# A change to a kernel

A Trainium2 kernel in raw Bass. Each change is traced through the code before it is run; then its result is given, and at the end why.

## The inputs

From the reference program:

~~~python
kernel_name = 'mk_prb_d1_jaxref_r2_887869'
_drawn_inputs = setup_inputs
def setup_inputs(seed: int=0):
    np.random.seed(seed)
    _w = jnp.asarray
    def _L0_attn_setup():
        import jax, jax.numpy as jnp
        import numpy as np
        HIDDEN = 1024
        NUM_HEADS = 16
        HEAD_DIM = HIDDEN // NUM_HEADS
        key = jax.random.key(seed)
        ks = jax.random.split(key, 5)
        B, S, H = (2, 1024, HIDDEN)
        qkv_bound = float(np.sqrt(6.0 / (H + 3 * H)))
        out_bound = float(np.sqrt(6.0 / (H + H)))
        return {'x': jax.random.normal(ks[0], (B, S, H), dtype=jnp.float32), 'W_qkv': jax.random.uniform(ks[1], (3 * H, H), minval=-qkv_bound, maxval=qkv_bound, dtype=jnp.float32), 'b_qkv': jnp.zeros((3 * H,), dtype=jnp.float32), 'W_out': jax.random.uniform(ks[2], (H, H), minval=-out_bound, maxval=out_bound, dtype=jnp.float32), 'b_out': jnp.zeros((H,), dtype=jnp.float32)}
    _L0_attn_in = _L0_attn_setup()
    def _L0_ffn_setup():
        import jax, jax.numpy as jnp
        import numpy as np
        FP8 = jnp.float8_e4m3fn
        key = jax.random.key(seed)
        k1, k2 = jax.random.split(key)
        input1 = jax.random.normal(k1, (2, 2048, 1024), dtype=jnp.float32)
        input2 = jax.random.normal(k2, (1024, 1024), dtype=jnp.float32)
        scale = jnp.array(0.5, dtype=jnp.float32)
        scale1 = jnp.array(0.5, dtype=jnp.float32)
        return {'input1': input1, 'input2': input2, 'scale': scale, 'scale1': scale1}
    _L0_ffn_in = _L0_ffn_setup()
    _d = {'L0_attn_x': _L0_attn_in['x'], 'L0_attn_W_qkv': _L0_attn_in['W_qkv'], 'L0_attn_b_qkv': _L0_attn_in['b_qkv'], 'L0_attn_W_out': _L0_attn_in['W_out'], 'L0_attn_b_out': _L0_attn_in['b_out'], 'L0_ffn_input2': _L0_ffn_in['input2'], 'L0_ffn_scale': _L0_ffn_in['scale'], 'L0_ffn_scale1': _L0_ffn_in['scale1']}
    _x0 = _d['L0_attn_x']
    _d['L0_attn_x'] = jax.random.normal(jax.random.fold_in(jax.random.key(seed), 1), (4, 1024, 1024), dtype=_x0.dtype)
    del _x0
    return _d
def setup_inputs(seed=0):
    import zlib
    import numpy as np
    out = dict(_drawn_inputs(seed))
    spreads = {'L0_attn_b_qkv': (0.0, 0.8), 'L0_attn_b_out': (0.0, 2.0)}
    factors = {'L0_attn_W_qkv': 8.0, 'L0_attn_W_out': 8.0}
    for name, (base, spread) in spreads.items():
        noise = np.random.default_rng([zlib.crc32(name.encode()), seed]).standard_normal(out[name].shape)
        drawn = base * np.exp(spread * noise) if base else spread * noise
        out[name] = jnp.asarray(drawn.astype(out[name].dtype))
    for name, factor in factors.items():
        out[name] = (out[name] * factor).astype(out[name].dtype)
    return out
~~~

## The kernel

This version passes the check below. Parts that the changes do not touch are left out, as marked.

~~~python
import concourse.bass as bass
from concourse import mybir
from contextlib import ExitStack
B, S, H = 4, 1024, 1024
HEADS, D = 16, 64
PAIRS = HEADS // 2
T = 128
NT = S // T
CH = 512
VW = 2 * D + 2
ST_UNITS = [
    [(0, 0, 512)],
    [(1, 128, 384), (3, 384, 128)],
    [(2, 256, 256), (6, 768, 256)],
    [(0, 512, 512)], [(1, 512, 512)], [(2, 512, 512)], [(3, 512, 512)],
    [(4, 512, 512)],
    [(5, 640, 384), (7, 896, 128)],
]
MAX_UNITS = [
    [(0, 0, 128), (2, 0, 384)],
    [(1, 0, 256), (5, 512, 256)],
    [(3, 0, 512)],
    [(4, 0, 512)],
    [(4, 512, 128), (6, 512, 384)],
    [(5, 0, 512)],
    [(6, 0, 512)],
    [(7, 0, 512)],
    [(7, 512, 512)],
]
NU = len(ST_UNITS)
SEGS = 4
def block_at(kb, qt):
    for u, parts in enumerate(ST_UNITS):
        off = 0
        for k, q0, w in parts:
            if k == kb and q0 <= qt * T < q0 + w:
                return u, off + qt * T - q0
            off += w
    raise ValueError((kb, qt))
def pair_steps(with_next, with_x):
    plan = []
    def spread(steps, start, every):
        plan.extend((start + i * every, step) for i, step in enumerate(steps))
    spread([("max", 1, u) for u in range(NU)], 2, 3)
    spread([("mt", 1, 0), ("mr", 1, 0)], 32, 5)
    spread([("st", 0, u) for u in range(NU)], 4, 4.5)
    spread([("pv", 0, 0), ("pv", 0, 1)], 22, 5)
    spread([("pv", 0, 2), ("pv", 0, 3)], 49, 4)
    spread([("st", 1, u) for u in range(NU)], 46, 4.4)
    spread([("pv", 1, 0), ("pv", 1, 1)], 68, 5)
    spread([("pv", 1, 2), ("pv", 1, 3)], 93, 4)
    spread([("ot", t, 0) for t in range(0, NT, 2)], 98, 0.5)
    if with_next:
        spread([("proj", n, s) for n in range(4) for s in range(SEGS)], 0, 3.6)
        spread([("max", 2, u) for u in range(NU)], 74, 2.3)
        spread([("mt", 2, 0), ("mr", 2, 0)], 96, 3)
    if with_x:
        x_at = 30 if with_next else 4
        spread([("xs", 0, 0), ("xn", 0, 0)], x_at, 8)
        spread([("xf", 0, 0), ("xf", 1, 0)], x_at + 20, 5)
        spread([("xm", 0, 0)], x_at + 28, 0)
        spread([("xb", 0, 0)], x_at + 64, 0)
    return [step for _, step in sorted(plan)]
def first_steps():
    out = [("ffn", t, half) for t in range(NT) for half in range(2)]
    v = [("v", t, half) for t in range(NT) for half in range(2)]
    out += v[:5] + [("proj", n, s) for n in range(4) for s in range(SEGS)]
    v = v[5:]
    mx = [("max", 2, u) for u in range(NU)] + [("mt", 2, 0)]
    out.append(v.pop(0))
    while v or mx:
        if v:
            out.append(v.pop(0))
        if mx:
            out.append(mx.pop(0))
    return out + [("mr", 2, 0)]
def is_unit(step):
    kind = step[0]
    return kind in ("max", "mt", "ot", "xf", "xb", "ffn", "v")
def has_hi(step):
    return is_unit(step) and step[0] not in ("max", "xb", "ffn")
def units(steps):
    return sum(map(is_unit, steps))
def his(steps):
    return sum(map(has_hi, steps))
W_ORDER = [24 + i for i in range(NT)] + [8 * g + p for p in range(PAIRS) for g in range(3)]
W_PRO, HI_PRO = 1 + 3 * NT + 2 * len(W_ORDER), 2 * NT + 2 * len(W_ORDER)
class Count:
    def __init__(self, f, out_units, with_x):
        self.first = f(first_steps())
        self.pair = f(pair_steps(True, with_x))
        self.last = f(pair_steps(False, with_x))
        self.at_out = self.first + (PAIRS - 1) * self.pair + self.last
        self.all = self.at_out + out_units
U = [Count(units, 2 * NT, x) for x in (False, True)]
HI = [Count(his, 0, x) for x in (False, True)]
assert U[0].pair % 3 == 0 and U[1].pair % 3 == 0 and U[1].all % 3 == 0
SHIFT = 32768.0
NEG = -1.0e30
def block_kernel(nc, x, w_qkv, b_qkv, w_out, b_out, w2, scale, scale1, out):
    fp32, f16, bf16 = mybir.dt.float32, mybir.dt.float16, mybir.dt.bfloat16
    u32 = mybir.dt.uint32
    ALU = mybir.AluOpType
    ACT = mybir.ActivationFunctionType
    AX = mybir.AxisListType
    w_d = nc.dram_tensor("w_split", (4 * NT, T, 2 * NT * T), f16, kind="Internal").ap()
    w2_d = nc.dram_tensor("w2_quantised", (NT, T, H), bf16, kind="Internal").ap()
    xs_d = nc.dram_tensor("x_split", (B * NT, T, 2 * NT * T), f16, kind="Internal").ap()
    xq_d = nc.dram_tensor("x_quantised", (B * NT, T, NT * T), bf16, kind="Internal").ap()
    y_d = nc.dram_tensor("ffn_part", (B * NT, T, H), fp32, kind="Internal").ap()
# ... lines 111 to 113 left out
    with ctx:
        def sem(name):
            return ctx.enter_context(nc.semaphore(name))
        def small(name, shape, dt):
            return ctx.enter_context(nc.sbuf_tensor(name, shape, dt))
        xs_r = small("xs_region", [T, 8192], fp32)
        v_r = small("v_region", [T, NT * HEADS * VW // 2], fp32)
        w_r = small("wqk_region", [T, 4096], fp32)
        s_r = small("stack_region", [T, 8192], fp32)
        p_r = small("p_region", [T, NU * CH], fp32)
        o_r = small("ot_region", [T, 8192], fp32)
        wo_r = small("wo_region", [T, 8192], fp32)
# ... lines 126 to 136 left out
        bias = small("biases", [T, 3, NT], fp32)
        sc = small("scalars", [T, 104], fp32)
        def tiles16(region, dt=f16):
            return region.bitcast(dt).rearrange("p (g l k f) -> p g l k f", l=2, k=NT, f=T)
        xs = tiles16(xs_r[:, :])
        WV = tiles16(o_r[:, :])
        WO = tiles16(wo_r[:, :])
        wqk = tiles16(w_r[:, :])
        V = v_r[:, :].bitcast(f16).rearrange("p (t h w) -> p t h w", t=NT, h=HEADS)
        w2q = w_r[:, :].bitcast(bf16).rearrange("p (k n) -> p k n", k=NT)
        P = p_r[:, :].bitcast(f16).rearrange("p (u l q) -> p u l q", u=NU, l=2)
        xq = p_r[:, 0:4096].bitcast(bf16).rearrange("p (t k f) -> p t k f", t=NT, k=NT)
        OT = o_r[:, :].bitcast(f16).rearrange("p (l g t) -> p l g t", l=2, g=PAIRS)
        stk = s_r[:, :].bitcast(f16).rearrange("p (r w t) -> p r w t", r=2, w=8)
        QA = [[stk[:, r, 2 * h, :] for h in range(2)] for r in range(2)]
        QB = [[stk[:, r, 2 * h + 1, :] for h in range(2)] for r in range(2)]
        KA = [[stk[:, r, 4 + h, :] for h in range(2)] for r in range(2)]
        KB = [[stk[:, r, 6 + h, :] for h in range(2)] for r in range(2)]
# ... lines 155 to 163 left out
        qk32 = [wo_r[:, 7168 + CH * i:7168 + CH * (i + 1)] for i in range(2)]
        raw = [reg[:, 1024 * i:1024 * i + 1024] for reg in (xs_r, v_r, s_r, o_r) for i in range(NT)]
        w2t, w2y, w2m, w2q32 = (w_r[:, 1024 * i:1024 * i + 1024] for i in range(4))
        w2b = w_r[:, 0:512].bitcast(bf16)
        wst = tiles16(p_r[:, 0:4096])
        col = {}
        def s_(name, n=1):
            if name not in col:
                col[name] = (sum(w for _, w in col.values()), n)
            a, w = col[name]
            return sc[:, a:a + w]
        WK = [ctx.enter_context(nc.psum_tensor(f"work{i}", [T, CH], fp32)) for i in range(3)]
        ST = [ctx.enter_context(nc.psum_tensor(f"scores{i}", [T, CH], fp32)) for i in range(3)]
        PV = ctx.enter_context(nc.psum_tensor("pv", [T, CH], fp32))
        PJ = ctx.enter_context(nc.psum_tensor("proj", [T, CH], fp32))
        work_full = sem("work_full")
        work_hi = sem("work_hi")
        work_free = sem("work_free")
# ... lines 182 to 188 left out
        pj_free = sem("pj_free")
# ... lines 190 to 193 left out
        stage_dma = [sem(f"stage_dma{i}") for i in range(2)]
# ... lines 195 to 203 left out
        wv_dma, wo_dma, w2q_dma = sem("wv_dma"), sem("wo_dma"), sem("w2q_dma")
        bout_dma = sem("bout_dma")
        raw_dma = [sem(f"raw_dma{i}") for i in range(NT)]
        misc_dma = sem("misc_dma")
        w2_dma = sem("w2_dma")
        w2_st = sem("w2_st")
        w_st = [sem(f"w_st{i}") for i in range(4)]
# ... lines 211 to 218 left out
        q_y, q_m, q_done = sem("q_y"), sem("q_m"), sem("q_done")
        w2_y, w2_m, w2_done = sem("w2_y"), sem("w2_m"), sem("w2_done")
# ... lines 221 to 223 left out
            def __init__(self, eng, s):
                self.eng, self.s, self.base, self.n = eng, s, 0, 0
            def step(self, ins):
                ins.then_inc(self.s, 1)
                self.n += 1
                self.eng.wait_ge(self.s, self.base + self.n)
        def until(eng, s, value):
            eng.wait_ge(s, value)
            eng.sem_inc(held, 1)
        def at(i):
            return slice(i, i + 1) if isinstance(i, int) else bass.ds(i, 1)
        def batches(eng, body):
            with eng.Fori(0, B - 1) as b:
                body(b, True)
            body(B - 1, False)
        def pairs(eng, body):
            with eng.Fori(0, PAIRS // 2 - 1) as j:
                for r in range(2):
                    body(2 * j + r, r, j, True, True)
            body(PAIRS - 2, 0, PAIRS // 2 - 1, True, False)
            body(PAIRS - 1, 1, PAIRS // 2 - 1, False, False)
        block = ctx.enter_context(nc.Block())
        @block.sync
        def _(sp):
# ... lines 248 to 250 left out
            def load_x(k, slot):
                sp.dma_start(xt[slot], x_t[k, :, :]).then_inc(x_dma[slot], 16)
            def store_x(k, free):
                until(sp, work_free, free)
                sp.dma_start(xs_d[k, :, :], wo_r[:, 5632:6656].bitcast(f16)).then_inc(xs_st, 16)
                sp.dma_start(xq_d[k, :, :], xqs).then_inc(xq_st, 16)
            load_x(0, 0)
            for t in range(NT):
                if t < NT - 1:
                    load_x(t + 1, (t + 1) % 2)
                if t == 0:
                    sp.dma_start(w2t, w2[0:T, :]).then_inc(w2_dma, 16)
                store_x(t, 3 + 1 + 3 * (t + 1))
            for i, w in enumerate(W_ORDER):
                if i % 4 == 3:
                    t = i // 4
                    sp.wait_ge(w2_done, t + 1)
                    sp.dma_start(w2_d[t, :, :], w2b).then_inc(w2_st, 16)
                    if t < NT - 1:
                        sp.wait_ge(w2_st, 16 * (t + 1))
                        sp.dma_start(w2t, w2[(t + 1) * T:(t + 2) * T, :]).then_inc(w2_dma, 16)
                sp.wait_ge(work_free, 3 + 1 + 3 * NT + 2 * (i + 1))
                sp.dma_start(w_d[w, :, :], p_r[:, 1024 * (i % 4):1024 * (i % 4) + 1024].bitcast(f16))\
                  .then_inc(w_st[i % 4], 16)
            sp.wait_ge(w2_st, 16 * NT)
            for q in w_st:
                sp.wait_ge(q, 16 * len(W_ORDER) // 4)
            def load_batch(b):
                until(sp, xs_st, (b + 1) * NT * 16)
                until(sp, xq_st, (b + 1) * NT * 16)
                sp.dma_start(xs_r[:, :].bitcast(f16).rearrange("p (t n) -> p t n", t=NT),
                             xs_d[bass.ds(b * NT, NT), :, :].rearrange("t p n -> p t n")).then_inc(xs_dma, 16)
            def load_quantised(b):
                sp.dma_start(p_r[:, 0:4096].bitcast(bf16).rearrange("p (t n) -> p t n", t=NT),
                             xq_d[bass.ds(b * NT, NT), :, :].rearrange("t p n -> p t n")).then_inc(xq_dma, 16)
                sp.dma_start(w2q, w2_d.rearrange("k p n -> p k n")).then_inc(w2q_dma, 16)
                sp.dma_start(bout, b_out.rearrange("(a n) -> a n", a=1).to_broadcast((T, H)))\
                  .then_inc(bout_dma, 16)
                for t in range(2):
                    sp.dma_start(xr[t], x_t[b * NT + t, :, :]).then_inc(xr_dma[t], 16)
            def load_pair(p, slot):
                for i in range(2):
                    sp.dma_start(w_r[:, 2048 * slot + 1024 * i:2048 * slot + 1024 * i + 1024].bitcast(f16),
                                 w_d[p + NT * i, :, :]).then_inc(w_dma[slot], 16)
            def stacks(n, r, gp):
                s, c = n % 2, slice((n % 2) * CH, (n % 2) * CH + CH)
                until(sp, pj_lo, 2 + gp * 4 + n + 1)
                for h in range(2):
                    rows = slice(D * h, D * h + D)
                    hi, lo = stage[rows, s, 0, :], stage[rows, s, 1, :]
                    if n < 2:
                        todo = [(stk[0:D, r, 2 * h:2 * h + 2, c], stage[rows, s, :, :]), (QA[r][h][D:T, c], hi)]
                    else:
                        todo = [(stk[0:D, r, 4 + h:8:2, c], stage[rows, s, 0:1, :].to_broadcast((D, 2, CH))),
                                (KA[r][h][D:T, c], lo)]
                    for dst, src in todo:
                        sp.dma_start(dst, src).then_inc(stage_dma[s], 16)
            sp.wait_ge(work_full, W_PRO)
            load_batch(0)
            load_quantised(0)
            def batch(b, with_x):
                n = U[with_x]
                base = b * U[1].all + W_PRO
                until(sp, work_full, base)
                sp.dma_start(o_r[:, :].bitcast(f16).rearrange("p (g n) -> p g n", g=NT),
                             w_d[2 * NT:3 * NT, :, :].rearrange("g p n -> p g n")).then_inc(wv_dma, 16)
                if with_x:
                    load_x((b + 1) * NT, 0)
                u = 0
                for step in first_steps():
                    kind, a, c = step
                    u += is_unit(step)
                    if kind == "ffn":
                        until(sp, work_free, base + 3 + u)
                        sp.dma_start(y_d[b * NT + a, :, c * CH:(c + 1) * CH], yst[c]).then_inc(y_st[c], 16)
                        if c == 1 and a + 2 < NT:
                            sp.dma_start(xr[a % 2], x_t[b * NT + a + 2, :, :]).then_inc(xr_dma[a % 2], 16)
                        if a == NT - 1 and c == 1:
                            load_pair(0, 0)
                            load_pair(1, 1)
                    elif kind == "proj" and c == SEGS - 1:
# ... lines 332 to 334 left out
                def pair(p, r, turn, with_next, more):
# ... lines 336 to 342 left out
                    for step in pair_steps(with_next, with_x):
# ... lines 344 to 348 left out
                        elif kind == "xb":
                            store_x((b + 1) * NT + p, k)
                            if not with_next:
                                load_batch(b + 1)
                                load_w_out()
                    if not with_next and not with_x:
                        load_w_out()
                def load_w_out():
                    sp.dma_start(wo_r[:, :].bitcast(f16).rearrange("p (g n) -> p g n", g=NT),
                                 w_d[3 * NT:4 * NT, :, :].rearrange("g p n -> p g n")).then_inc(wo_dma, 16)
                pairs(sp, pair)
                until(sp, st_full, 1 + (b + 1) * PAIRS * 2 * NU)
                for t in range(2):
                    sp.dma_start(yt[t], y_d[b * NT + t, :, :]).then_inc(y_dma[t], 16)
                if with_x:
                    until(sp, pv_full, 4 + (b + 1) * PAIRS * 8)
                    load_quantised(b + 1)
                for t in range(NT):
                    until(sp, work_free, base + 3 + n.at_out + 2 * (t + 1))
                    sp.dma_start(out_t[b * NT + t, :, :], yt[t % 2]).then_inc(out_st[t % 2], 16)
                    if t + 2 < NT:
# ... lines 370 to 375 left out
        def _(pe):
# ... lines 377 to 380 left out
            def x_rows(g, slot, bank, k):
                pe.wait_ge(xn_ready, k + 1)
                for i in range(4):
                    ins = pe.transpose(bank[:, i * T:(i + 1) * T],
                                       xt[slot][:, (4 * g + i) * T:(4 * g + i + 1) * T], ident[:, :])
                ins.then_inc(work_full, 1)
            def x_quantised(bank, k):
                pe.wait_ge(q_done, k + 1)
                tb = bank[:, :].bitcast(bf16)
                for i in range(NT):
                    ins = pe.transpose(tb[:, i * T:(i + 1) * T], xqt[:, i * T:(i + 1) * T], identb[:, :])
                ins.then_inc(work_full, 1)
# ... lines 393 to 409 left out
            def split_product(bank, n, stationary, moving, lo=0, hi=None):
                for k in range(lo, n if hi is None else hi):
                    for i, (a, b) in enumerate(((0, 0), (0, 1), (1, 0))):
                        ins = pe.matmul(bank[:, :], stationary(a, k), moving(b, k),
                                        start=(k == 0 and i == 0), stop=(k == n - 1 and i == 2))
                return ins
            def batch(b, with_x):
                nu = U[with_x]
                base = b * U[1].all + W_PRO
                def proj(n, seg, s, gp):
                    kind, c = n // 2, n % 2
                    if seg == 0:
                        pe.wait_ge(pj_free, gp * 4 + n + 1)
                    ins = split_product(PJ, NT, lambda l, k: wqk[:, 2 * s + kind, l, k, :],
                                        lambda l, k: xs[:, 4 * c:4 * c + 4, l, k, :],
                                        seg * NT // SEGS, (seg + 1) * NT // SEGS)
                    if seg == SEGS - 1:
                        ins.then_inc(pj_full, 1)
                def maxima(h, u, r, bank, free):
                    pe.wait_ge(work_free, free)
                    off = 0
                    for qt, k, w in MAX_UNITS[u]:
                        ins = pe.matmul(bank[:, off:off + w], QA[r][h][:, qt * T:(qt + 1) * T],
                                        KA[r][h][:, k:k + w], start=True, stop=True)
                        if k <= qt * T < k + w:
                            d = off + qt * T - k
                            ins = pe.matmul(bank[:, d:d + T], identb[:, :], maskb[:, :],
                                            start=False, stop=True, skip_group_check=True)
                        off += w
                    ins.then_inc(work_full, 1)
                def max_transpose(h, bank, free, ready):
                    pe.wait_ge(work_free, free)
                    pe.wait_ge(m_ready, ready)
                    pe.transpose(bank[0:NT, 0:T], m_neg[:, h, :], ident[:, :]).then_inc(work_full, 1)
                u = 0
                for step in first_steps():
# ... lines 446 to 448 left out
                    if kind == "ffn":
# ... lines 450 to 453 left out
                        for k in range(NT):
                            ins = pe.matmul(bank[:, :], xq[:, a, k, :], w2q[:, k, c * CH:(c + 1) * CH],
                                            start=(k == 0), stop=(k == NT - 1))
                        ins.then_inc(work_full, 1)
                    elif kind == "v":
                        if a == 0 and c == 0:
                            pe.wait_ge(wv_dma, (b + 1) * 16)
                            pe.wait_ge(xs_dma, (b + 1) * 16)
                        pe.wait_ge(work_free, free)
                        split_product(bank, NT, lambda l, k: xs[:, a, l, k, :],
                                      lambda l, k: WV[:, 4 * c:4 * c + 4, l, k, :]).then_inc(work_full, 1)
                    elif kind == "proj":
                        if a == 0 and c == 0:
                            pe.wait_ge(w_dma[0], b * PAIRS * 16 + 32)
                        proj(a, c, 0, b * PAIRS)
                    elif kind == "max":
                        if c == 0:
                            for s in range(2):
                                pe.wait_ge(stage_dma[s], 64 + (b * PAIRS + 1) * 128)
                        maxima(0, c, 0, bank, free)
                    elif kind == "mt":
                        max_transpose(0, bank, free, b * HEADS + 1)
                    u += is_unit(step)
                def pair(p, r, turn, with_next, more):
                    gp = b * PAIRS + p
                    u = 0
                    for step in pair_steps(with_next, with_x):
# ... lines 481 to 518 left out
                        elif kind == "proj":
                            if a == 0 and c == 0:
                                pe.wait_ge(w_dma[1 - r], (b * (PAIRS // 2) + turn + r + 1) * 32)
                            proj(a, c, 1 - r, gp + 1)
                        elif kind == "max":
                            if a == 2 and c == 0:
                                for s in range(2):
                                    pe.wait_ge(stage_dma[s], 64 + (gp + 2) * 128)
                            maxima(a % 2, c, r if a == 1 else 1 - r, bank, free)
                        elif kind == "mt":
                            max_transpose(a % 2, bank, free, gp * 2 + a + 1)
                        elif kind == "xf":
                            pe.wait_ge(work_free, free)
                            x_rows(a, r, bank, (b + 1) * NT + p)
                        elif kind == "xb":
# ... lines 534 to 545 left out
                for t in range(NT):
                    for half in range(2):
                        u = nu.at_out + 2 * t + half
                        pe.wait_ge(work_free, base + u + 1)
                        split_product(WK[(W_PRO + u) % 3], PAIRS,
                                      lambda l, k: OT[:, l, k, t * T:(t + 1) * T],
                                      lambda l, k: WO[:, 4 * half:4 * half + 4, l, k, :]).then_inc(work_full, 1)
            batches(pe, batch)
        @block.scalar
        def _(act):
            for i in range(NT):
                for g, src in enumerate((w_qkv[0:H, :], w_qkv[H:2 * H, :], w_qkv[2 * H:3 * H, :], w_out)):
                    act.dma_start(raw[NT * g + i], src[i * T:(i + 1) * T, :]).then_inc(raw_dma[i], 16)
            def x_scaled(k, slot):
                act.wait_ge(xn_ready, k + 1)
                if not (isinstance(k, int) and k == 0):
                    act.wait_ge(q_done, k)
                act.activation(qy, xt[slot], ACT.Copy, scale=s_("scale_x")).then_inc(q_y, 1)
            def x_hi(k, g, bank, full):
                act.wait_ge(work_full, full)
                if g == 0 and not (isinstance(k, int) and k == 0):
                    act.wait_ge(xs_st, k * 16)
                act.activation(xst[:, 0, 4 * g:4 * g + 4, :], bank[:, :].rearrange("p (k f) -> p k f", k=4),
                               ACT.Copy).then_inc(work_hi, 1)
# ... lines 570 to 575 left out
            act.wait_ge(sc_ready, 2)
            for i, w in enumerate(W_ORDER):
                m = w // NT
                if i % 4 == 0:
                    t = i // 4
                    act.wait_ge(w2_dma, 16 * (t + 1))
                    act.activation(w2y, w2t, ACT.Copy, scale=s_("scale1")).then_inc(w2_y, 1)
                for g in range(2):
                    n = 1 + 3 * NT + 2 * i + g
                    act.wait_ge(work_full, n + 1)
                    if i >= 4:
                        act.wait_ge(w_st[i % 4], 16 * (i // 4))
                    act.activation(wst[:, i % 4, 0, 4 * g:4 * g + 4, :],
                                   WK[n % 3][:, :].rearrange("p (k f) -> p k f", k=4), ACT.Copy,
                                   scale=s_("w_s", 4)[:, m:m + 1]).then_inc(work_hi, 1)
            def rows_to_stack(h, r, k):
                until(act, work_free, k)
                for part in range(2):
                    act.dma_start(QB[r][h][D + part:D + part + 1, :], m_hl[:, h, part, :]).then_inc(m_dma[h], 16)
# ... lines 595 to 597 left out
                def proj(n, gp):
                    s = n % 2
                    until(act, stage_dma[s], 64 + gp * 128 + (n // 2) * 64)
                    act.wait_ge(pj_free, 1 + gp * 4 + n + 1)
                    act.activation(stage[:, s, 0, :], qk32[s], ACT.Copy).then_inc(pj_hi, 1)
                def max_rows(h, full, bank, gp):
                    act.wait_ge(work_full, full)
                    act.wait_ge(m_dma[h], 32 + gp * 32)
                    act.activation(m_hl[:, h, 0, :], bank[0:NT, 0:T], ACT.Copy, scale=1.0 / SHIFT)\
                       .then_inc(work_hi, 1)
# ... lines 608 to 666 left out
        def _(v):
            me = Chain(v, dve)
            def rounding(y, m, done):
                me.step(v.tensor_scalar(m.bitcast(u32), y.bitcast(u32), 0x7F800000, None, ALU.bitwise_and))
                v.tensor_scalar(m, m, 2.0 ** -6, 1.5 * 2.0 ** 20, ALU.max, ALU.mult).then_inc(done, 1)
            X_CHAIN = 4
            def x_statistics(k, turn, slot):
                a, stats = xt[slot], s_("stats", 12)
                v.wait_ge(x_dma[slot], 16 * (turn + 1))
                v.bn_stats(stats[:, 0:6], a[:, 0:CH])
                me.step(v.bn_stats(stats[:, 6:12], a[:, CH:H]))
                v.sem_inc(held, 1)
                me.step(v.bn_aggr(s_("mv", 2), stats))
                v.tensor_scalar(s_("var"), s_("mv", 2)[:, 1:2], 1e-5, None, ALU.add).then_inc(var_ready, 1)
            def x_normalised(k, slot):
                v.wait_ge(rstd_ready, k + 1)
                me.step(v.tensor_scalar(s_("rs10"), s_("rstd"), 2.0 ** 10, None, ALU.mult))
                v.tensor_scalar(xt[slot], xt[slot], s_("mv", 2)[:, 0:1], s_("rs10"), ALU.subtract, ALU.mult)\
                 .then_inc(xn_ready, 1)
            def x_rounding(k):
                v.wait_ge(q_y, k + 1)
                rounding(qy, qm, q_m)
            def x_lo(g, bank, hi_n):
                v.wait_ge(work_hi, hi_n)
                hi, lo = (xst[:, l, 4 * g:4 * g + 4, :] for l in range(2))
                v.tensor_tensor(lo, bank[:, :].rearrange("p (k f) -> p k f", k=4), hi, ALU.subtract)\
                 .then_inc(work_free, 1)
            def x_quantised(k, bank, full):
                v.wait_ge(work_full, full)
                if not (isinstance(k, int) and k == 0):
                    v.wait_ge(xq_st, k * 16)
                v.tensor_copy(xqs, bank[:, :].bitcast(bf16)).then_inc(work_free, 1)
# ... lines 699 to 717 left out
            rmx = s_("rmx", 4 * NT)
            def raw_maxima(t, g):
                if g == 0:
                    v.wait_ge(raw_dma[t], 64)
                return v.tensor_reduce(rmx[:, NT * g + t:NT * g + t + 1], raw[NT * g + t], AX.X, ALU.max,
                                       apply_absolute_value=True)
            for t in range(NT):
                x_statistics(t, t // 2, t % 2)
                if t >= 1:
                    raw_maxima(t - 1, 0)
                x_normalised(t, t % 2)
                if t >= 1:
                    n = 1 + 3 * (t - 1) + 2
                    x_quantised(t - 1, WK[n % 3], n + 1)
                    raw_maxima(t - 1, 1)
                x_rounding(t)
                for g in range(2):
                    n = 1 + 3 * t + g
# ... lines 736 to 753 left out
            def power(dst, src, e):
                return v.tensor_scalar(dst.bitcast(u32), src.bitcast(u32), -1.0, float((254 + e) << 23),
                                       ALU.mult, ALU.add)
# ... lines 757 to 770 left out
            me.step(v.reciprocal(e2, s_("scale1")))
            v.tensor_tensor(s_("c_f"), e1, e2, ALU.mult).then_inc(sc_ready, 1)
            for i, w in enumerate(W_ORDER):
                m = w // NT
                if i % 4 == 0:
                    v.wait_ge(w2_y, i // 4 + 1)
                    rounding(w2y, w2m, w2_m)
                for g2 in range(2):
                    n = 1 + 3 * NT + 2 * i + g2
# ... lines 780 to 789 left out
            def batch(b, with_x):
# ... lines 791 to 793 left out
                def proj(n, gp, p):
                    v.wait_ge(pj_full, gp * 4 + n + 1)
                    v.wait_ge(pj_lo, gp * 4 + n + 1)
                    v.tensor_scalar(qk32[n % 2], PJ[:, :], s_("c_q") if n < 2 else s_("c_k"),
                                    bias[:, n // 2, at(p)], ALU.mult, ALU.add).then_inc(pj_free, 1)
                def maxima(h, u, bank, full):
                    v.wait_ge(work_full, full)
                    off = 0
                    for qt, k, w in MAX_UNITS[u]:
                        ins = v.tensor_reduce(m_part[:, h, qt, k // CH:k // CH + 1],
                                              bank[:, off:off + w], AX.X, ALU.max)
                        off += w
                    ins.then_inc(work_free, 1)
                    if u == NU - 1:
                        v.wait_ge(work_free, full + 3)
                        v.tensor_reduce(m_neg[:, h, :], m_part[:, h, :, :], AX.X, ALU.max,
                                        negate=True).then_inc(m_ready, 1)
                def max_rows(h, bank, hi_n):
                    v.wait_ge(work_hi, hi_n)
                    v.scalar_tensor_tensor(out=m_hl[:, h, 1, :], in0=bank[0:NT, 0:T],
                                           scalar=1.0 / SHIFT, in1=m_hl[:, h, 0, :],
                                           op0=ALU.mult, op1=ALU.subtract).then_inc(work_free, 1)
# ... lines 816 to 899 left out
        def _(g):
# ... lines 901 to 913 left out
            Q_CHAIN = 3
            def quantise(k, ready, done, y, m, q, dst):
                g.wait_ge(ready, k + 1)
                me.step(g.tensor_tensor(y, y, m, ALU.add))
                me.step(g.tensor_tensor(q, y, m, ALU.subtract))
                g.sem_inc(held, 1)
                me.step(g.tensor_scalar(y, q, 2.0 ** 119 * 1.125, 0.0, ALU.mult, ALU.mult))
                g.tensor_tensor(dst, q, y, ALU.add).then_inc(done, 1)
            def x_rstd(k):
                g.wait_ge(var_ready, k + 1)
                g.tensor_tensor(s_("rstd"), s_("var"), s_("half"), ALU.pow).then_inc(rstd_ready, 1)
            x_rstd(0)
            for t in range(NT):
                if t >= 1:
                    g.wait_ge(work_full, 1 + 3 * t)
                quantise(t, q_m, q_done, qy, qm, qq, xqt)
                if t + 1 < NT:
                    x_rstd(t + 1)
            g.wait_ge(mx_ready, 1)
            g.partition_all_reduce(s_("g", 7), s_("mx", 7), T, bass.bass_isa.ReduceOp.max).then_inc(gmax, 1)
            for t in range(NT):
                quantise(t, w2_m, w2_done, w2y, w2m, w2q32, w2b)
            chain0 = me.n
            def batch(b, with_x):
                nu = U[with_x]
                base = b * U[1].all + W_PRO
                g.wait_ge(bout_dma, (b + 1) * 16)
                for t in range(NT):
                    g.wait_ge(xr_dma[t % 2], b * 64 + 16 * (t // 2 + 1))
                    g.tensor_tensor(xr[t % 2], xr[t % 2], bout, ALU.add).then_inc(xb_ready, 1)
                def proj(n, gp):
                    g.wait_ge(pj_hi, gp * 4 + n + 1)
                    g.tensor_tensor(stage[:, n % 2, 1, :], qk32[n % 2], stage[:, n % 2, 0, :],
                                    ALU.subtract).then_inc(pj_lo, 1)
                for kind, a, c in first_steps():
                    if kind == "proj" and c == SEGS - 1:
                        proj(a, b * PAIRS)
                def pair(p, r, turn, with_next, more):
                    gp = b * PAIRS + p
                    me.base, me.n = chain0 + (b * NT + p) * Q_CHAIN, 0
                    for kind, a, c in pair_steps(with_next, with_x):
                        if kind == "proj" and c == SEGS - 1:
                            proj(a, gp + 1)
                        if kind == "pv":
                            n = a * 4 + c
                            g.wait_ge(pv_free, 1 + gp * 8 + n + 1)
                            if n == 0:
                                g.wait_ge(work_full, base + nu.first + p * nu.pair)
                            dst = ost[:, 2 * c:2 * c + 2, a * D:(a + 1) * D]
                            g.tensor_tensor(dst, pv_num[:, n % 2, :, :],
                                            pv_rec[:, n % 2, :, :].to_broadcast((T, 2, D)),
                                            ALU.mult).then_inc(o_done, 1)
                        elif kind == "xs":
                            x_rstd((b + 1) * NT + p)
                        elif kind == "xm":
                            g.wait_ge(work_full, base + nu.first + p * nu.pair)
                            quantise((b + 1) * NT + p, q_m, q_done, qy, qm, qq, xqt)
                pairs(g, pair)
            batches(g, batch)
_INS = ['L0_attn_x', 'L0_attn_W_qkv', 'L0_attn_b_qkv', 'L0_attn_W_out', 'L0_attn_b_out',
        'L0_ffn_input2', 'L0_ffn_scale', 'L0_ffn_scale1']
_OUTS = [((B, S, H), 'float32')]
def kernel(**inputs):
# ... lines 977 to 982 left out
    for name in _INS:
# ... lines 984 to 987 left out
        args.append(nc.dram_tensor(f"in_{name}_dram", a.shape, _mybir.dt.from_np(a.dtype), kind="ExternalInput").ap())
    for i, (shape, dtype) in enumerate(_OUTS):
        dt = _mybir.dt.from_np(_np.dtype(dtype))
        args.append(nc.dram_tensor(f"out_{i}_dram", shape, dt, kind="ExternalOutput").ap())
# ... lines 992 to 996 left out
~~~

## The check

Each version is built for the chip and then run in the instruction-level simulator with its race detector on. The run must end, and the outputs must be finite and agree with the reference within bounds. A version can fail by a data race, a semaphore race, a deadlock, NaN or inf, wrong values, a read of memory that it has not written, or a refusal by the build. The simulator fills memory that was never written with NaN and refuses most reads of bytes that still belong to an earlier tile.

## Change 1, to the kernel above

~~~diff
--- before.py
+++ after.py
@@ -18,15 +18,17 @@
 ]
 MAX_UNITS = [
     [(0, 0, 128), (2, 0, 384)],
-    [(1, 0, 256), (5, 512, 256)],
     [(3, 0, 512)],
     [(4, 0, 512)],
-    [(4, 512, 128), (6, 512, 384)],
     [(5, 0, 512)],
     [(6, 0, 512)],
     [(7, 0, 512)],
+    [(1, 0, 256), (5, 512, 256)],
+    [(4, 512, 128), (6, 512, 384)],
     [(7, 512, 512)],
 ]
+PROJ_UNITS = [(1, 0), (0, 0), (0, 1), (1, 1)]
+MAX_NEEDS = {0: [(0, 64), (1, 64)], 2: [(0, 128)], 6: [(1, 128)]}
 NU = len(ST_UNITS)
 SEGS = 4
 def block_at(kb, qt):
@@ -43,23 +45,24 @@
         plan.extend((start + i * every, step) for i, step in enumerate(steps))
     spread([("max", 1, u) for u in range(NU)], 2, 3)
     spread([("mt", 1, 0), ("mr", 1, 0)], 32, 5)
-    spread([("st", 0, u) for u in range(NU)], 4, 4.5)
+    spread([("st", 0, u) for u in range(NU)], 5, 4.4)
     spread([("pv", 0, 0), ("pv", 0, 1)], 22, 5)
-    spread([("pv", 0, 2), ("pv", 0, 3)], 49, 4)
-    spread([("st", 1, u) for u in range(NU)], 46, 4.4)
-    spread([("pv", 1, 0), ("pv", 1, 1)], 68, 5)
-    spread([("pv", 1, 2), ("pv", 1, 3)], 93, 4)
-    spread([("ot", t, 0) for t in range(0, NT, 2)], 98, 0.5)
+    spread([("pv", 0, 2), ("pv", 0, 3)], 50, 5)
+    spread([("st", 1, u) for u in range(NU)], 47, 4.4)
+    spread([("pv", 1, 0), ("pv", 1, 1)], 71, 6)
+    spread([("pv", 1, 2), ("pv", 1, 3)], 94, 3)
+    spread([("ot", t, 0) for t in range(0, NT, 2)], 98, 0.7)
     if with_next:
-        spread([("proj", n, s) for n in range(4) for s in range(SEGS)], 0, 3.6)
-        spread([("max", 2, u) for u in range(NU)], 74, 2.3)
-        spread([("mt", 2, 0), ("mr", 2, 0)], 96, 3)
+        spread([("proj", n, s) for n in range(4) for s in range(SEGS)], 0, 4.2)
+        spread([("max", 2, u) for u in range(6)], 66, 2.8)
+        spread([("max", 2, u) for u in range(6, NU)], 84, 2.5)
+        spread([("mt", 2, 0), ("mr", 2, 0)], 95, 3)
     if with_x:
         x_at = 30 if with_next else 4
         spread([("xs", 0, 0), ("xn", 0, 0)], x_at, 8)
         spread([("xf", 0, 0), ("xf", 1, 0)], x_at + 20, 5)
-        spread([("xm", 0, 0)], x_at + 28, 0)
-        spread([("xb", 0, 0)], x_at + 64, 0)
+        spread([("xm", 0, 0)], x_at + (32 if with_next else 16), 0)
+        spread([("xb", 0, 0)], x_at + (64 if with_next else 40), 0)
     return [step for _, step in sorted(plan)]
 def first_steps():
     out = [("ffn", t, half) for t in range(NT) for half in range(2)]
@@ -83,7 +86,8 @@
     return sum(map(is_unit, steps))
 def his(steps):
     return sum(map(has_hi, steps))
-W_ORDER = [24 + i for i in range(NT)] + [8 * g + p for p in range(PAIRS) for g in range(3)]
+W_ORDER = [NT * m + i for m in (0, 2, 3, 1) for i in range(NT)]
+W2_EVERY = 3
 W_PRO, HI_PRO = 1 + 3 * NT + 2 * len(W_ORDER), 2 * NT + 2 * len(W_ORDER)
 class Count:
     def __init__(self, f, out_units, with_x):
@@ -164,8 +168,8 @@
         qk32 = [wo_r[:, 7168 + CH * i:7168 + CH * (i + 1)] for i in range(2)]
         raw = [reg[:, 1024 * i:1024 * i + 1024] for reg in (xs_r, v_r, s_r, o_r) for i in range(NT)]
         w2t, w2y, w2m, w2q32 = (w_r[:, 1024 * i:1024 * i + 1024] for i in range(4))
-        w2b = w_r[:, 0:512].bitcast(bf16)
-        wst = tiles16(p_r[:, 0:4096])
+        w2b = p_r[:, 4096:4608].bitcast(bf16)
+        wst = tiles16(wo_r[:, 0:4096])
         col = {}
         def s_(name, n=1):
             if name not in col:
@@ -254,27 +258,21 @@
                 until(sp, work_free, free)
                 sp.dma_start(xs_d[k, :, :], wo_r[:, 5632:6656].bitcast(f16)).then_inc(xs_st, 16)
                 sp.dma_start(xq_d[k, :, :], xqs).then_inc(xq_st, 16)
+            def load_raw(i):
+                for g, src in enumerate((w_qkv[0:H, :], w_qkv[H:2 * H, :], w_qkv[2 * H:3 * H, :], w_out)):
+                    sp.dma_start(raw[NT * g + i], src[i * T:(i + 1) * T, :]).then_inc(raw_dma[i], 16)
             load_x(0, 0)
+            load_x(1, 1)
+            load_raw(0)
+            load_raw(1)
             for t in range(NT):
-                if t < NT - 1:
+                if 1 <= t < NT - 1:
                     load_x(t + 1, (t + 1) % 2)
+                if t + 2 < NT:
+                    load_raw(t + 2)
                 if t == 0:
                     sp.dma_start(w2t, w2[0:T, :]).then_inc(w2_dma, 16)
                 store_x(t, 3 + 1 + 3 * (t + 1))
-            for i, w in enumerate(W_ORDER):
-                if i % 4 == 3:
-                    t = i // 4
-                    sp.wait_ge(w2_done, t + 1)
-                    sp.dma_start(w2_d[t, :, :], w2b).then_inc(w2_st, 16)
-                    if t < NT - 1:
-                        sp.wait_ge(w2_st, 16 * (t + 1))
-                        sp.dma_start(w2t, w2[(t + 1) * T:(t + 2) * T, :]).then_inc(w2_dma, 16)
-                sp.wait_ge(work_free, 3 + 1 + 3 * NT + 2 * (i + 1))
-                sp.dma_start(w_d[w, :, :], p_r[:, 1024 * (i % 4):1024 * (i % 4) + 1024].bitcast(f16))\
-                  .then_inc(w_st[i % 4], 16)
-            sp.wait_ge(w2_st, 16 * NT)
-            for q in w_st:
-                sp.wait_ge(q, 16 * len(W_ORDER) // 4)
             def load_batch(b):
                 until(sp, xs_st, (b + 1) * NT * 16)
                 until(sp, xq_st, (b + 1) * NT * 16)
@@ -283,9 +281,12 @@
             def load_quantised(b):
                 sp.dma_start(p_r[:, 0:4096].bitcast(bf16).rearrange("p (t n) -> p t n", t=NT),
                              xq_d[bass.ds(b * NT, NT), :, :].rearrange("t p n -> p t n")).then_inc(xq_dma, 16)
+            def load_w2():
                 sp.dma_start(w2q, w2_d.rearrange("k p n -> p k n")).then_inc(w2q_dma, 16)
+            def load_b_out():
                 sp.dma_start(bout, b_out.rearrange("(a n) -> a n", a=1).to_broadcast((T, H)))\
                   .then_inc(bout_dma, 16)
+            def load_xr(b):
                 for t in range(2):
                     sp.dma_start(xr[t], x_t[b * NT + t, :, :]).then_inc(xr_dma[t], 16)
             def load_pair(p, slot):
@@ -293,27 +294,46 @@
                     sp.dma_start(w_r[:, 2048 * slot + 1024 * i:2048 * slot + 1024 * i + 1024].bitcast(f16),
                                  w_d[p + NT * i, :, :]).then_inc(w_dma[slot], 16)
             def stacks(n, r, gp):
-                s, c = n % 2, slice((n % 2) * CH, (n % 2) * CH + CH)
+                kind, half = PROJ_UNITS[n]
+                s, c = n % 2, slice(half * CH, half * CH + CH)
                 until(sp, pj_lo, 2 + gp * 4 + n + 1)
                 for h in range(2):
                     rows = slice(D * h, D * h + D)
                     hi, lo = stage[rows, s, 0, :], stage[rows, s, 1, :]
-                    if n < 2:
+                    if kind == 0:
                         todo = [(stk[0:D, r, 2 * h:2 * h + 2, c], stage[rows, s, :, :]), (QA[r][h][D:T, c], hi)]
                     else:
                         todo = [(stk[0:D, r, 4 + h:8:2, c], stage[rows, s, 0:1, :].to_broadcast((D, 2, CH))),
                                 (KA[r][h][D:T, c], lo)]
                     for dst, src in todo:
                         sp.dma_start(dst, src).then_inc(stage_dma[s], 16)
-            sp.wait_ge(work_full, W_PRO)
-            load_batch(0)
-            load_quantised(0)
+            for i, w in enumerate(W_ORDER):
+                if i % W2_EVERY == W2_EVERY - 1 and i // W2_EVERY < NT:
+                    t = i // W2_EVERY
+                    if t < NT - 1:
+                        sp.wait_ge(w2_y, t + 1)
+                        sp.dma_start(w2t, w2[(t + 1) * T:(t + 2) * T, :]).then_inc(w2_dma, 16)
+                    sp.wait_ge(w2_done, t + 1)
+                    sp.dma_start(w2_d[t, :, :], w2b).then_inc(w2_st, 16)
+                sp.wait_ge(work_free, 3 + 1 + 3 * NT + 2 * (i + 1))
+                sp.dma_start(w_d[w, :, :], wo_r[:, 1024 * (i % 4):1024 * (i % 4) + 1024].bitcast(f16))\
+                  .then_inc(w_st[i % 4], 16)
+                if i == NT - 1:
+                    load_batch(0)
+                    load_quantised(0)
+                if i == 2 * NT - 1:
+                    load_b_out()
+                    load_xr(0)
+                if i == W2_EVERY * NT:
+                    sp.wait_ge(w2_st, 16 * NT)
+                    load_w2()
+            for q in w_st:
+                sp.wait_ge(q, 16 * len(W_ORDER) // 4)
             def batch(b, with_x):
                 n = U[with_x]
                 base = b * U[1].all + W_PRO
                 until(sp, work_full, base)
-                sp.dma_start(o_r[:, :].bitcast(f16).rearrange("p (g n) -> p g n", g=NT),
-                             w_d[2 * NT:3 * NT, :, :].rearrange("g p n -> p g n")).then_inc(wv_dma, 16)
+                wv_rows = o_r[:, :].bitcast(f16).rearrange("p (g n) -> p g n", g=NT)
                 if with_x:
                     load_x((b + 1) * NT, 0)
                 u = 0
@@ -325,6 +345,10 @@
                         sp.dma_start(y_d[b * NT + a, :, c * CH:(c + 1) * CH], yst[c]).then_inc(y_st[c], 16)
                         if c == 1 and a + 2 < NT:
                             sp.dma_start(xr[a % 2], x_t[b * NT + a + 2, :, :]).then_inc(xr_dma[a % 2], 16)
+                        if c == 1 and a < NT // 2:
+                            sp.dma_start(wv_rows[:, 2 * a:2 * a + 2, :],
+                                         w_d[2 * NT + 2 * a:2 * NT + 2 * a + 2, :, :].rearrange("g p n -> p g n"))\
+                              .then_inc(wv_dma, 16)
                         if a == NT - 1 and c == 1:
                             load_pair(0, 0)
                             load_pair(1, 1)
@@ -349,8 +373,8 @@
                         elif kind == "xb":
                             store_x((b + 1) * NT + p, k)
                             if not with_next:
+                                load_w_out()
                                 load_batch(b + 1)
-                                load_w_out()
                     if not with_next and not with_x:
                         load_w_out()
                 def load_w_out():
@@ -363,6 +387,9 @@
                 if with_x:
                     until(sp, pv_full, 4 + (b + 1) * PAIRS * 8)
                     load_quantised(b + 1)
+                    load_w2()
+                    load_b_out()
+                    load_xr(b + 1)
                 for t in range(NT):
                     until(sp, work_free, base + 3 + n.at_out + 2 * (t + 1))
                     sp.dma_start(out_t[b * NT + t, :, :], yt[t % 2]).then_inc(out_st[t % 2], 16)
@@ -417,7 +444,7 @@
                 nu = U[with_x]
                 base = b * U[1].all + W_PRO
                 def proj(n, seg, s, gp):
-                    kind, c = n // 2, n % 2
+                    kind, c = PROJ_UNITS[n]
                     if seg == 0:
                         pe.wait_ge(pj_free, gp * 4 + n + 1)
                     ins = split_product(PJ, NT, lambda l, k: wqk[:, 2 * s + kind, l, k, :],
@@ -457,7 +484,7 @@
                         ins.then_inc(work_full, 1)
                     elif kind == "v":
                         if a == 0 and c == 0:
-                            pe.wait_ge(wv_dma, (b + 1) * 16)
+                            pe.wait_ge(wv_dma, (b + 1) * 64)
                             pe.wait_ge(xs_dma, (b + 1) * 16)
                         pe.wait_ge(work_free, free)
                         split_product(bank, NT, lambda l, k: xs[:, a, l, k, :],
@@ -467,9 +494,8 @@
                             pe.wait_ge(w_dma[0], b * PAIRS * 16 + 32)
                         proj(a, c, 0, b * PAIRS)
                     elif kind == "max":
-                        if c == 0:
-                            for s in range(2):
-                                pe.wait_ge(stage_dma[s], 64 + (b * PAIRS + 1) * 128)
+                        for s, count in MAX_NEEDS.get(c, []):
+                            pe.wait_ge(stage_dma[s], 64 + b * PAIRS * 128 + count)
                         maxima(0, c, 0, bank, free)
                     elif kind == "mt":
                         max_transpose(0, bank, free, b * HEADS + 1)
@@ -521,9 +547,9 @@
                                 pe.wait_ge(w_dma[1 - r], (b * (PAIRS // 2) + turn + r + 1) * 32)
                             proj(a, c, 1 - r, gp + 1)
                         elif kind == "max":
-                            if a == 2 and c == 0:
-                                for s in range(2):
-                                    pe.wait_ge(stage_dma[s], 64 + (gp + 2) * 128)
+                            if a == 2:
+                                for s, count in MAX_NEEDS.get(c, []):
+                                    pe.wait_ge(stage_dma[s], 64 + (gp + 1) * 128 + count)
                             maxima(a % 2, c, r if a == 1 else 1 - r, bank, free)
                         elif kind == "mt":
                             max_transpose(a % 2, bank, free, gp * 2 + a + 1)
@@ -553,9 +579,6 @@
             batches(pe, batch)
         @block.scalar
         def _(act):
-            for i in range(NT):
-                for g, src in enumerate((w_qkv[0:H, :], w_qkv[H:2 * H, :], w_qkv[2 * H:3 * H, :], w_out)):
-                    act.dma_start(raw[NT * g + i], src[i * T:(i + 1) * T, :]).then_inc(raw_dma[i], 16)
             def x_scaled(k, slot):
                 act.wait_ge(xn_ready, k + 1)
                 if not (isinstance(k, int) and k == 0):
@@ -576,9 +599,11 @@
             act.wait_ge(sc_ready, 2)
             for i, w in enumerate(W_ORDER):
                 m = w // NT
-                if i % 4 == 0:
-                    t = i // 4
+                if i % W2_EVERY == 0 and i // W2_EVERY < NT:
+                    t = i // W2_EVERY
                     act.wait_ge(w2_dma, 16 * (t + 1))
+                    if t >= 1:
+                        act.wait_ge(w2_done, t)
                     act.activation(w2y, w2t, ACT.Copy, scale=s_("scale1")).then_inc(w2_y, 1)
                 for g in range(2):
                     n = 1 + 3 * NT + 2 * i + g
@@ -721,14 +746,15 @@
                     v.wait_ge(raw_dma[t], 64)
                 return v.tensor_reduce(rmx[:, NT * g + t:NT * g + t + 1], raw[NT * g + t], AX.X, ALU.max,
                                        apply_absolute_value=True)
+            x_statistics(0, 0, 0)
             for t in range(NT):
-                x_statistics(t, t // 2, t % 2)
-                if t >= 1:
-                    raw_maxima(t - 1, 0)
                 x_normalised(t, t % 2)
+                if t + 1 < NT:
+                    x_statistics(t + 1, (t + 1) // 2, (t + 1) % 2)
                 if t >= 1:
                     n = 1 + 3 * (t - 1) + 2
                     x_quantised(t - 1, WK[n % 3], n + 1)
+                    raw_maxima(t - 1, 0)
                     raw_maxima(t - 1, 1)
                 x_rounding(t)
                 for g in range(2):
@@ -772,8 +798,8 @@
             v.tensor_tensor(s_("c_f"), e1, e2, ALU.mult).then_inc(sc_ready, 1)
             for i, w in enumerate(W_ORDER):
                 m = w // NT
-                if i % 4 == 0:
-                    v.wait_ge(w2_y, i // 4 + 1)
+                if i % W2_EVERY == 1 and i // W2_EVERY < NT:
+                    v.wait_ge(w2_y, i // W2_EVERY + 1)
                     rounding(w2y, w2m, w2_m)
                 for g2 in range(2):
                     n = 1 + 3 * NT + 2 * i + g2
@@ -794,8 +820,9 @@
                 def proj(n, gp, p):
                     v.wait_ge(pj_full, gp * 4 + n + 1)
                     v.wait_ge(pj_lo, gp * 4 + n + 1)
-                    v.tensor_scalar(qk32[n % 2], PJ[:, :], s_("c_q") if n < 2 else s_("c_k"),
-                                    bias[:, n // 2, at(p)], ALU.mult, ALU.add).then_inc(pj_free, 1)
+                    kind = PROJ_UNITS[n][0]
+                    v.tensor_scalar(qk32[n % 2], PJ[:, :], s_(("c_q", "c_k")[kind]),
+                                    bias[:, kind, at(p)], ALU.mult, ALU.add).then_inc(pj_free, 1)
                 def maxima(h, u, bank, full):
                     v.wait_ge(work_full, full)
                     off = 0
@@ -924,14 +951,16 @@
                 g.tensor_tensor(s_("rstd"), s_("var"), s_("half"), ALU.pow).then_inc(rstd_ready, 1)
             x_rstd(0)
             for t in range(NT):
+                if t + 1 < NT:
+                    x_rstd(t + 1)
                 if t >= 1:
                     g.wait_ge(work_full, 1 + 3 * t)
                 quantise(t, q_m, q_done, qy, qm, qq, xqt)
-                if t + 1 < NT:
-                    x_rstd(t + 1)
             g.wait_ge(mx_ready, 1)
             g.partition_all_reduce(s_("g", 7), s_("mx", 7), T, bass.bass_isa.ReduceOp.max).then_inc(gmax, 1)
             for t in range(NT):
+                if t >= 1:
+                    g.wait_ge(w2_st, 16 * t)
                 quantise(t, w2_m, w2_done, w2y, w2m, w2q32, w2b)
             chain0 = me.n
             def batch(b, with_x):
~~~

### Trace

1. The hunks in order.
 - `MAX_UNITS` is reordered; `PROJ_UNITS` and `MAX_NEEDS` are new.
 - `pair_steps` gets new positions; the "max 2" list is split 6 + 3.
 - `W_ORDER` becomes m = 0, 2, 3, 1; `W2_EVERY = 3`.
 - `w2b` moves to `p_r[:, 4096:4608]`, `wst` to `wo_r[:, 0:4096]`.
 - SP: `load_raw` arrives from the scalar queue, `load_x(1, 1)` is hoisted, the W store loop moves after `stacks` with early loads, and `load_quantised` is split.
 - SP batch: WV is loaded in four pieces (`wv_dma`); `load_w_out` is moved.
 - PE: `PROJ_UNITS`, `wv_dma` 64, `MAX_NEEDS`.
 - ACT: raw loads removed, W2 pacing changed, a `w2_done` wait added.
 - DVE: the prologue x loop is reordered; W2 rounding moves to i % 3 == 1; `proj` goes by kind.
 - GpSimd: `x_rstd(t + 1)` comes before `quantise(t)`; a `w2_st` wait is added.

2. `MAX_NEEDS` and `PROJ_UNITS`. The new stage order is n=0: K half 0, n=1: Q half 0, n=2: Q half 1, n=3: K half 1. Each n sends 2 heads × 2 DMAs × 16 = 64 on `stage_dma[n % 2]`. Units 0 and 1 use q tiles 0, 2, 3 with K below 512, so n=0 and n=1 suffice: (0, 64), (1, 64). Units 2 to 5 are q 4, 5, 6, 7 with k below 512, so Q half 1 (n=2, slot 0) at 128 is enough. Units 6 to 8 use k from 512, so n=3, slot 1 at 128. The unit with `(1, 0, 256), (5, 512, 256)` is index 6, as needed. This holds.

3. The `wv_dma` count. Four pieces for a = 0 to 3, each +16, make 64 per batch; PE waits for `(b + 1) * 64`. The row slices 0:2, 2:4, 4:6, 6:8 cover all eight groups.

4. W2 pacing. ACT at i=0 writes `w2y` and signals `w2_y` 1; DVE at i=1 rounds it; GpSimd quantises into `w2b`; SP at i=2 waits `w2_y` 1, reloads `w2t`, waits `w2_done` 1 and stores. ACT at i=3 waits `w2_dma` 32 and `w2_done` 1. In the middle, t=4, ACT at i=12 waits `w2_dma` 80, issued by SP at i=11. Last, t=7: ACT i=21, DVE i=22, SP i=23. Is `w2b` overwritten under its store? GpSimd waits `w2_st` 16·t before `quantise(t)`, which closes that, and it also keeps one store at a time on that semaphore. `load_w2` at i=24 waits for 128, after all users of `w_r` are done.

5. Early loads by SP. At i=7, m=0 (raw in `xs_r`) has been freed through `work_free`, so `load_batch(0)` overwrites dead bytes. At i=15, m=2 (`s_r`) is free; where `bout` and `xr` lie is left out. Does the new `wst` meet x buffers in `wo_r`? The places of `xt`, `qy` and `qm` are also left out. ACT's writes wait for `work_full` values past all x units of the prologue, and SP waits for every `w_st` before the batch, so a meeting with x traffic is ordered as far as printed.

6. DVE prologue hazards. In the new order `x_normalised(t)` is followed by `x_statistics(t + 1)`, whose `bn_aggr` overwrites `mv`. Between them the second `bn_stats` is stepped through the `dve` semaphore; the Trainium skill's PSUM page calls the VectorE queue strict FIFO, so the read of `mv` precedes the overwrite. `rstd` is rewritten only after `var_ready` t+2, raised after the stepped `rs10` read. The data is safe.

7. The waits of the same hunk. Can `x_statistics(t + 1)` always get its tile? It begins with `v.wait_ge(x_dma[slot], 16 * (turn + 1))`.
 - t=0: `x_statistics(1, 0, 1)` waits `x_dma[1]` 16. `load_x(1, 1)` is issued up front, so this is met. DVE goes on to `x_rounding(0)` and the two lo units of tile 0 (n = 1, 2).
 - t=1: `x_normalised(1, 1)`, then `x_statistics(2, 1, 0)` waits `x_dma[0]` >= 32. The second load on slot 0 is `load_x(2, 0)`, which SP issues at its t=1 under `if 1 <= t < NT - 1`.

8. What SP does before that. At t=0 it skips `load_x`, issues `load_raw(2)` and `w2t`, then enters `store_x(0, 3 + 1 + 3 * 1)`, whose first line is `until(sp, work_free, free)`: a blocking `wait_ge(work_free, 7)`. `load_x(2, 0)` stands after it in SP's program.

9. Who brings `work_free` to 7? Is the offset of 3 an initial credit? Later waits agree: a bank is taken for unit n at `n + 1` (`pe.wait_ge(work_free, base + u + 1)`), and unit n is known freed at 3 + n + 1, so three credits stand for three banks. The value 7 is therefore units 0, 1, 2 and 3 freed. Unit 3 is n = 1 + 3·0 + 2, the quantised transpose of tile 0, freed by `v.tensor_copy(xqs, ...).then_inc(work_free, 1)` in `x_quantised(0, WK[0], 4)`.

10. Where does DVE run `x_quantised(0)`? In its t=1 trip, under `if t >= 1`, below the new `x_statistics(t + 1, ...)`. Before that point `work_free` is at most 3 + units 0, 1, 2 = 6. Tile 1's lo units come later still on DVE, so nothing else supplies the seventh increment.

11. The cycle: DVE waits for `x_dma[0]` 32; that needs SP's `load_x(2, 0)`; SP waits for `work_free` 7; that needs DVE's `x_quantised(0)`, queued behind its own wait. In the earlier order the t=1 trip asked for tile 1, loaded before any `store_x`, and tile 2 only at t=2, after `x_quantised(0)` had run. Hoisting `load_x(1, 1)` gives no help for tile 2, as two slots hold only tiles 0 and 1.

12. Could hidden lines break it? The SP loop, `store_x`, and the DVE loop down to `x_rounding(t)` are printed. The initial credit sits in unseen code, but every printed wait fixes it at 3. GpSimd blocks as well, its `x_rstd(2)` waiting for `var_ready` 3.

13. Weighing. The numbering, W2 pacing and early loads trace clean. The prologue cycle depends on no timing and is reached at the second x tile, before any output. The forecast is a hang.

Verdict before the run: it deadlocks (chance of passing: 3 in 100).

### Result

The version deadlocked.

~~~text
DeadlockException: Deadlock detected!
simulate(): machine quiescent with 10 timeline(s) still parked — deadlock:
  Core 0: DVE waits for SP, SP waits for DVE.
  The program has branches, so an instruction said to be still to come may never run.
  Core 0: DVE is stuck at I-10855 (BNStats, kernel.py:701): x_dma0 (Sem121) is 16 and must be >= 32. SP I-74 (DMACopy, kernel.py:256) would add 16, but comes 3 instructions after I-71, where SP is stuck; 4 more instructions would add to it.
  Core 0: SP is stuck at I-71 (EventSemaphore, just before kernel.py:259): work_free (Sem102) is 6 and must be >= 7. DVE I-10863 (TensorCopy, kernel.py:723) would add 1, but comes 5 instructions after I-10855, where DVE is stuck; 385 more instructions would add to it.
  Core 0: PL is stuck at I-14067 (TensorTensor, kernel.py:951): var_ready (Sem160) is 2 and must be >= 3. DVE I-10861 (TensorScalarPtr, kernel.py:705) would add 1, but comes 4 instructions after I-10855, where DVE is stuck; 9 more instructions would add to it.
  Core 0: PE is stuck at I-1185 (EventSemaphore, just before kernel.py:418): work_free (Sem102) is 6 and must be >= 7. DVE I-10863 (TensorCopy, kernel.py:723) would add 1, but com
~~~

## Trying a fix

Steps 7 to 11 found this fault: DVE at line 701 wants x_dma0 32, SP before line 259 wants work_free 7, and each holds the other's increment. A repair must run x_quantised(t - 1) before x_statistics(t + 1); reordering DVE keeps store_x as the guard for reloading the slot.

~~~diff
--- before.py
+++ after.py
@@ -750,6 +750,4 @@
             for t in range(NT):
                 x_normalised(t, t % 2)
-                if t + 1 < NT:
-                    x_statistics(t + 1, (t + 1) // 2, (t + 1) % 2)
                 if t >= 1:
                     n = 1 + 3 * (t - 1) + 2
@@ -757,4 +755,6 @@
                     raw_maxima(t - 1, 0)
                     raw_maxima(t - 1, 1)
+                if t + 1 < NT:
+                    x_statistics(t + 1, (t + 1) // 2, (t + 1) % 2)
                 x_rounding(t)
                 for g in range(2):
~~~

In trip 1, x_quantised(0) brings work_free to 7, SP leaves store_x(0) and issues load_x(2, 0), and only then does DVE ask for it. GpSimd's x_rstd(t + 1) comes after quantise(t - 1), so no new cycle forms, and the dve count is unchanged. The main risk is a hidden fault: load_w_out now writes wo_r without first waiting for the last store_x to finish reading it. Chance of passing: 66 in 100.

The patched version passed the check.

The run confirms that the cycle is gone and that no printed check fails behind it; the patched version was not run on a chip. "A repair must run" is false: SP could instead load tile t + 2 before `store_x(t, ...)`, under its own guard for the slot's reads. "Only then" is too strong: DVE may already be waiting. The patch cures, giving up statistics ahead of `x_quantised(t - 1)` and, beyond need, of `raw_maxima`.

## Why change 1 failed

Each queue stops at an unmet wait, so a wait may not stand ahead of the work that leads to its own increment. The rule comes from the code and the message. Before the change, from tile 2 on, DVE asked for a tile only after the copy that lets SP past the `store_x` ahead of its load, and SP's wait in `store_x` also protected the slot from being overwritten. A chip would hang too; the Trainium skill's page on debugging hangs lists an unsatisfiable set of semaphore waits as a cause.

The trace in hindsight. The forecast of a hang was right, and steps 7 to 11 decided it. Step 9 inferred three initial credits from printed waits, since the lines that grant them are left out; the reported count fits that. Step 5 rested on unseen places of `xt`, `qy`, `qm`, `bout` and `xr`, and said so. The failing run stopped before the code of steps 2 to 5. The patched version keeps those lines and met no fault there, though no run tested them alone; it changes the vector order of step 6 by putting the quantised copy and the raw maxima between the two calls. The trace listed the move of `load_w_out` but did not weigh it against the last `store_x`, whose DMA reads `wo_r[:, 5632:6656]`. The check raised nothing there, but no printed wait stands between that read and the load that overwrites it. Within one ring the later write comes after the earlier read; across DMA engines the order of issue gives no such order.

To carry over. When a change moves a consumer's wait one trip earlier in a queue, find the load that satisfies it and check that no blocking wait ahead of that load needs, directly or through other queues, an increment now queued behind the moved wait. If the load is moved ahead of such a wait instead, list the buffer reads that the wait was protecting.
